# A change to a kernel

A Trainium2 kernel in Tile for eight cores. Each change is traced through the code before it is run; then its result is given, and at the end why.

## The inputs

From the reference program:

~~~python
kernel_name = 'mk_adj_resnorm_d1_adj_r2_b3974e'
_drawn_inputs = setup_float32
def setup_float32(seed: int=0):
    np.random.seed(seed)
    _w = jnp.asarray
    def _rec_inputs():
        import jax
        import jax.numpy as jnp
        _gk = jax.random.key(0)
        x = -0.0002928 + 1 * jax.random.normal(jax.random.fold_in(_gk, 1), (2048, 512), jnp.float32)
        _w = (1.0 + jnp.arange(2048, dtype=jnp.float32)) ** (-0.5)
        _w = _w / _w.mean()
        _pij = jnp.clip(0.00195312 * _w[:, None] * _w[None, :], 0.0, 1.0)
        _a = jax.random.uniform(jax.random.fold_in(_gk, 2), (2048, 2048)) < _pij
        _af = _a.astype(jnp.float32)
        adj = _af
        return (x, adj)
    x, adj = _rec_inputs()
    def _L0_gnn_setup():
        import jax, jax.numpy as jnp
        import numpy as np
        N = 2048
        D_IN = 512
        H = 16
        DH = D_IN // H
        ALPHA = 0.2
        MASK_VAL = -65500.0
        key = jax.random.key(0)
        ks = jax.random.split(key, 7)
        x = jax.random.normal(ks[0], (N, D_IN), dtype=jnp.float32)
        adj = jax.random.randint(ks[1], (N, N), 0, 2).astype(jnp.float32)
        s = 1.0 / np.sqrt(D_IN)
        W_seq = jax.random.normal(ks[2], (D_IN, D_IN), dtype=jnp.float32) * s
        a1 = jax.random.normal(ks[3], (DH,), dtype=jnp.float32) / np.sqrt(DH)
        a2 = jax.random.normal(ks[4], (DH,), dtype=jnp.float32) / np.sqrt(DH)
        W_out = jax.random.normal(ks[5], (D_IN, D_IN), dtype=jnp.float32) * s
        b_out = jax.random.normal(ks[6], (D_IN,), dtype=jnp.float32) * 0.01
        return {'x': x, 'adj': adj, 'W_seq': W_seq, 'a1': a1, 'a2': a2, 'W_out': W_out, 'b_out': b_out}
    _L0_gnn_all = _L0_gnn_setup()
    _L0_gnn_in = {k: v for k, v in _L0_gnn_all.items() if k in ('W_seq', 'a1', 'a2', 'W_out', 'b_out')}
    del _L0_gnn_all
    return {'x': x, 'adj': adj, 'L0_gnn_W_seq': _L0_gnn_in['W_seq'], 'L0_gnn_a1': _L0_gnn_in['a1'], 'L0_gnn_a2': _L0_gnn_in['a2'], 'L0_gnn_W_out': _L0_gnn_in['W_out'], 'L0_gnn_b_out': _L0_gnn_in['b_out']}
def setup_float32(seed=0):
    import zlib
    import numpy as np
    out = dict(_drawn_inputs(seed))
    spreads = {}
    factors = {'L0_gnn_b_out': 7.183}
    for name, (base, spread) in spreads.items():
        noise = np.random.default_rng([zlib.crc32(name.encode()), seed]).standard_normal(out[name].shape)
        drawn = base * np.exp(spread * noise) if base else spread * noise
        out[name] = jnp.asarray(drawn.astype(out[name].dtype))
    for name, factor in factors.items():
        out[name] = (out[name] * factor).astype(out[name].dtype)
    return out
def setup_inputs():
    return {k: jnp.asarray(v).astype(jnp.bfloat16) for k, v in setup_float32(0).items()}
~~~

## The kernel

This version passes the check below.

~~~python
import contextlib
import concourse.bass as bass
import concourse.tile as tile
from concourse import mybir
from concourse.libnrt import PhysicalAddress, get_dma_mask_from_physical, logical_to_physical_core_id
from concourse.masks import make_identity
A = mybir.AluOpType
ACT = mybir.ActivationFunctionType
AX = mybir.AxisListType
ET = mybir.EngineType
BF = mybir.dt.bfloat16
F32 = mybir.dt.float32
G8 = [list(range(8))]
NJ = 16
NI = 16
W33 = 33
BANKS = ((0, 6), (6, 11), (11, 16))
NACT = (0, 0, 2, 0, 2, 0, 2, 2, 0, 2, 2, 0, 2, 2, 0, 0)
SAFE = 20.0
HALVES = (0, 1, 2, 3, 5)
def bank(it):
    b = 0 if it < 6 else 1 if it < 11 else 2
    return b, it - BANKS[b][0]
def input_shard_spec():
    return {"L0_gnn_W_seq": (None, ("core_a", "core_b", "hbm"))}
def exact_attention(tc, xT, w, waf, wa, ident, adj, hid):
    nc = tc.nc
    with (
        tc.sbuf_pool(name="xone", bufs=1) as op,
        tc.sbuf_pool(name="xrow", bufs=2) as rp,
        tc.psum_pool(name="xps", bufs=2) as ps,
    ):
        lo = op.tile([128, 4, 4], BF, name="lo")
        for q in range(2):
            nc.vector.tensor_tensor(out=lo[:, :, q * 2:q * 2 + 2], in0=waf[:, q].rearrange("p (k h) -> p k h", h=2),
                                    in1=wa[:, :, q * 2:q * 2 + 2], op=A.subtract)
        parts = [(v, k) for v in (wa, lo) for k in range(4)]
        zero = op.tile([128, 128], BF, name="zero")
        nc.vector.memset(zero[:], 0.0)
        V = op.tile([128, NJ, 64], BF, name="V")
        s2 = op.tile([128, 2, 2048], F32, name="s2")
        s1 = op.tile([128, NI, 2], F32, name="s1")
        with tc.For_i(0, NJ, 1) as c:
            rows = bass.ds(c * 128, 128)
            pv = ps.tile([128, 512], F32, name="a")
            for k in range(4):
                nc.tensor.matmul(pv[:, 0:64], xT[:, k, rows], w[:, k, :], start=(k == 0), stop=(k == 3))
            nc.vector.tensor_copy(out=V[:, bass.ds(c, 1), :].rearrange("p c d -> p (c d)"), in_=pv[:, 0:64])
            sc = ps.tile([128, 512], F32, name="b")
            for n, (v, k) in enumerate(parts):
                nc.tensor.matmul(sc[:, 0:2], xT[:, k, rows], v[:, k, 0:2], start=(n == 0), stop=(n == 7))
            nc.vector.tensor_copy(out=s1[:, bass.ds(c, 1), :].rearrange("p c h -> p (c h)"), in_=sc[:, 0:2])
        for h in range(2):
            with tc.For_i(0, 2048, 512) as q:
                cols = bass.ds(q, 512)
                sc = ps.tile([128, 512], F32, name="a")
                for n, (v, k) in enumerate(parts):
                    nc.tensor.matmul(sc[:], v[:, k, 2 + h:3 + h].to_broadcast([128, 128]), xT[:, k, cols],
                                     start=(n == 0), stop=(n == 7))
                nc.vector.tensor_copy(out=s2[:, h, cols], in_=sc[:])
        with tc.For_i(0, NI, 1) as it, tc.For_i(0, 2, 1) as h:
            arow = rp.tile([128, 2048], BF, name="arow")
            nc.sync.dma_start(out=arow[:], in_=adj[bass.ds(it * 128, 128), :])
            z = rp.tile([128, 2048], F32, name="z")
            m = rp.tile([128, 4], F32, name="m")
            nc.vector.tensor_copy(out=m[:, 3:4], in_=s1[:, bass.ds(it, 1), bass.ds(h, 1)].rearrange("p c h -> p (c h)"))
            nc.vector.tensor_scalar(out=z[:], in0=s2[:, bass.ds(h, 1), :].rearrange("p h i -> p (h i)"),
                                    scalar1=m[:, 3:4], scalar2=None, op0=A.add)
            nc.vector.scalar_tensor_tensor(out=z[:], in0=z[:], scalar=0.2, in1=z[:], op0=A.mult, op1=A.max)
            nb = rp.tile([128, 2048], F32, name="nb")
            nc.vector.tensor_scalar(out=nb[:], in0=arow[:], scalar1=-1.0, scalar2=65500.0, op0=A.add, op1=A.mult)
            nc.vector.tensor_tensor(out=z[:], in0=z[:], in1=nb[:], op=A.add)
            nc.vector.tensor_reduce(out=m[:, 0:1], in_=z[:], axis=AX.X, op=A.max)
            nc.vector.tensor_scalar(out=m[:, 0:1], in0=m[:, 0:1], scalar1=-1.0, scalar2=None, op0=A.mult)
            P = rp.tile([128, 2048], BF, name="P")
            nc.scalar.activation(out=P[:], in_=z[:], func=ACT.Exp, bias=m[:, 0:1], scale=1.0, accum_out=m[:, 1:2])
            nc.vector.reciprocal(out=m[:, 2:3], in_=m[:, 1:2])
            o = ps.tile([128, 512], F32, name="b")
            nc.tensor.matmul(o[:, 0:32], zero[:], V[:, 0, 0:32], start=True, stop=False, skip_group_check=True)
            with tc.For_i(0, NJ, 1) as c:
                pt = ps.tile([128, 128], BF, name="c")
                nc.tensor.transpose(pt[:], P[:, bass.ds(c * 128, 128)], ident[:])
                PT = rp.tile([128, 128], BF, name="PT")
                nc.vector.tensor_copy(out=PT[:], in_=pt[:])
                nc.tensor.matmul(o[:, 0:32], PT[:], V[:, bass.ds(c, 1), bass.ds(h * 32, 32)].rearrange("p c d -> p (c d)"),
                                 start=False, stop=False, skip_group_check=True)
            nc.vector.tensor_scalar(out=hid[:, bass.ds(it, 1), bass.ds(h * 32, 32)].rearrange("p i d -> p (i d)"),
                                    in0=o[:, 0:32], scalar1=m[:, 2:3], scalar2=None, op0=A.mult)
def kernel(tc, ins, outs):
    nc = tc.nc
    x, adj = ins["x"], ins["adj"]
    out = outs[0]
    with (
        tc.sbuf_pool(name="const", bufs=1) as cp,
        tc.sbuf_pool(name="keep", bufs=1) as kp,
    ):
        w = cp.tile([128, 4, 64], BF, name="w")
        nc.scalar.dma_start(out=w[:], in_=ins["L0_gnn_W_seq"].rearrange("(k p) c -> p k c", p=128))
        a12 = cp.tile([128, 2, 32], BF, name="a12")
        nc.scalar.dma_start(out=a12[:, 0, :], in_=ins["L0_gnn_a1"][:].partition_broadcast(128))
        nc.scalar.dma_start(out=a12[:, 1, :], in_=ins["L0_gnn_a2"][:].partition_broadcast(128))
        nc.scalar.preload_act_table_set("natural_log_exp_and_others")
        wo = kp.tile([128, 4, 512], BF, name="wo")
        bo = cp.tile([1, 512], BF, name="bo")
        xn = kp.tile([128, 2, 512], BF, name="xn")
        hid = kp.tile([128, NI, 64], BF, name="hid")
        hall = kp.tile([128, 2, 8, 64], BF, name="hall")
        ones = cp.tile([128, 256], BF, name="ones")
        nc.vector.memset(ones[:], 1.0)
        ident = cp.tile([128, 128], BF, name="ident")
        make_identity(nc, ident[:])
        eps = cp.tile([128, 1], F32, name="eps")
        nc.gpsimd.memset(eps[:], 1e-5)
        with contextlib.ExitStack() as attention:
            bp = attention.enter_context(tc.sbuf_pool(name="big", bufs=1))
            main = contextlib.ExitStack()
            mpool = main.enter_context(tc.sbuf_pool(name="mm", bufs=6))
            ppool = main.enter_context(tc.sbuf_pool(name="pm", bufs=4))
            wk = main.enter_context(tc.psum_pool(name="work", bufs=2))
            xT = bp.tile([128, 4, 2048], BF, name="xT")
            aT = bp.tile([128, NJ, 2048], BF, name="aT")
            aO = bp.tile([128, NJ, 256], BF, name="aO")
            ih_ = [slice(0, 1024), slice(1024, 2048)]
            for k in range(0, 4, 2):
                nc.sync.dma_start_transpose(xT[:, k:k + 2, ih_[0]], x[ih_[0], k * 128:(k + 2) * 128])
            nc.sync.dma_start_transpose(aT[:, 0:2, ih_[0]], adj[ih_[0], 0:256])
            for k in range(0, 4, 2):
                nc.sync.dma_start_transpose(xT[:, k:k + 2, ih_[1]], x[ih_[1], k * 128:(k + 2) * 128])
            nc.sync.dma_start_transpose(aT[:, 0:2, ih_[1]], adj[ih_[1], 0:256])
            pid = nc.sync.partition_id()
            for c in range(2, NJ, 2):
                nc.sync.dma_start_transpose(aT[:, c:c + 2, :], adj[:, c * 128:(c + 2) * 128])
                if c == 10:
                    nc.sync.dma_start_transpose(aO[:], adj[bass.ds(pid * 256, 256), :])
            nc.sync.dma_start(out=wo[:], in_=ins["L0_gnn_W_out"].rearrange("(k p) c -> p k c", p=128))
            nc.sync.dma_start(out=bo[:], in_=ins["L0_gnn_b_out"][None, :])
            nc.sync.dma_start(out=xn[:], in_=x[bass.ds(pid * 256, 256), :].rearrange("(g p) f -> p g f", p=128))
            wa = cp.tile([128, 4, 4], BF, name="wa")
            prod = cp.tile([128, 2, 8, 32], F32, name="prod")
            waf = cp.tile([128, 2, 8], F32, name="waf")
            wv = w[:].rearrange("p k (h d) -> p (k h) d", d=32)
            for s in range(2):
                eng = nc.vector if s == 0 else nc.gpsimd
                eng.tensor_tensor(
                    out=prod[:, s], in0=wv, in1=a12[:, s, None, :].to_broadcast([128, 8, 32]), op=A.mult)
            for s in range(2):
                nc.vector.tensor_reduce(out=waf[:, s], in_=prod[:, s], axis=AX.X, op=A.add)
                nc.vector.tensor_copy(
                    out=wa[:, :, s * 2:(s + 1) * 2], in_=waf[:, s].rearrange("p (k h) -> p k h", h=2))
            R = bp.tile([128, 2, 2, 1024], BF, name="R")
            G = [cp.tile([128, 8, 2], F32, name=f"G{i}") for i in range(2)]
            nG = [cp.tile([128, 8, 2], F32, name=f"nG{i}") for i in range(2)]
            Fx = [cp.tile([128, 8, 2], F32, name=f"F{i}") for i in range(2)]
            VF = [bp.tile([128, 4, 2, W33], BF, name=f"VF{i}") for i in range(4)]
            VE = [bp.tile([128, 4, 2 * W33], BF, name=f"VE{i}") for i in range(4)]
            smax = cp.tile([128, 2], F32, name="smax")
            cu = cp.tile([128, 2 * W33], BF, name="cu")
            wide = cp.tile([128, 1], BF, name="wide")
            wide_i = cp.tile([1, 1], mybir.dt.int32, name="wide_i")
            emo = cp.tile([128, 2], F32, name="emo")
            em = cp.tile([128, 8, 2], F32, name="em")
            Us = bp.tile([128, NI, 2 * W33], BF, name="Us")
            rec = cp.tile([128, NI, 2], F32, name="rec")
            Ms, Ps = {}, {}
            def keyside_mm(ps, i, ks):
                for k in ks:
                    for c in range(8):
                        nc.tensor.matmul(ps[:, c, :], xT[:, k, (i * 8 + c) * 128:(i * 8 + c + 1) * 128], wa[:, k, :],
                                         start=(k == 0 and c == 0), stop=(k == 3), skip_group_check=True)
            def keyside_act(ps, i):
                nc.scalar.activation(out=G[i][:], in_=ps[:, :, 2:4], func=ACT.Exp, scale=0.8)
                nc.scalar.activation(out=Fx[i][:], in_=ps[:, :, 2:4], func=ACT.Exp, scale=0.2)
                nc.gpsimd.tensor_scalar(out=nG[i][:], in0=G[i][:], scalar1=-1.0, scalar2=None, op0=A.mult)
            def keyside_max(ps, i):
                nc.vector.tensor_reduce(out=smax[:, i:i + 1], in_=ps[:], axis=AX.XY, op=A.max,
                                        apply_absolute_value=True)
            def values_mm(pv, q):
                for c in range(4):
                    for k in range(4):
                        nc.tensor.matmul(pv[:, c].rearrange("p h d -> p (h d)"),
                                         xT[:, k, (q * 4 + c) * 128:(q * 4 + c + 1) * 128], w[:, k, :],
                                         start=(k == 0), stop=(k == 3))
            def values_dve(pv, q):
                fs = Fx[q // 2][:, (q % 2) * 4:(q % 2) * 4 + 4, :]
                nc.vector.tensor_tensor(out=VF[q][:, :, :, 0:32], in0=pv[:],
                                        in1=fs[:, :, :, None].to_broadcast([128, 4, 2, 32]), op=A.mult)
            def values_pool(q):
                sl = slice((q % 2) * 4, (q % 2) * 4 + 4)
                nc.gpsimd.tensor_copy(out=VF[q][:, :, :, 32], in_=Fx[q // 2][:, sl, :])
                nc.gpsimd.tensor_tensor(out=VE[q][:].rearrange("p c (h w) -> p c h w", w=W33), in0=VF[q][:],
                                        in1=G[q // 2][:, sl, :, None].to_broadcast([128, 4, 2, W33]), op=A.mult)
            def new_m(c):
                if c not in Ms:
                    Ms[c] = mpool.tile([128, 2, 2, 1024], BF, name="M")
                return Ms[c]
            def new_p(c):
                if c not in Ps:
                    Ps[c] = ppool.tile([128, 2, 2, 1024], BF, name="P")
                return Ps[c]
            def max_op(c, h, halves):
                M = new_m(c)
                o = M[:, :, h, :] if len(halves) == 2 else M[:, halves[0], h, :]
                r = R[:, :, h, :] if len(halves) == 2 else R[:, halves[0], h, :]
                if h < NACT[c]:
                    nc.scalar.activation(out=o, in_=r, func=ACT.Relu, bias=nG[c // 8][:, c % 8, h:h + 1], scale=1.0)
                else:
                    nc.vector.tensor_scalar(out=o, in0=r, scalar1=G[c // 8][:, c % 8, h:h + 1], scalar2=None, op0=A.max)
            def max_act(c, halves=(0, 1)):
                for h in range(NACT[c]):
                    max_op(c, h, halves)
            def max_dve(c, halves=(0, 1)):
                for h in (1, 0):
                    if h >= NACT[c]:
                        max_op(c, h, halves)
            def mask(eng, c, ih, hs):
                a, b = hs[0], hs[-1] + 1
                if b - a == 1:
                    eng.tensor_tensor(out=new_p(c)[:, ih, a, :], in0=Ms[c][:, ih, a, :], in1=aT[:, c, ih_[ih]], op=A.mult)
                else:
                    eng.tensor_tensor(out=new_p(c)[:, ih, a:b], in0=Ms[c][:, ih, a:b],
                                      in1=aT[:, c, None, ih_[ih]].to_broadcast([128, 2, 1024]), op=A.mult)
            RQ = [(1, 0), (1, 1), (0, 0), (0, 1)]
            def r_mm(rps, ih, n, ks):
                h, f = RQ[n]
                o = ih * 1024 + f * 512
                for k in ks:
                    nc.tensor.matmul(rps[n][:], wa[:, k, h:h + 1].to_broadcast([128, 128]), xT[:, k, o:o + 512],
                                     start=(k == 0), stop=(k == 3))
            def r_exp(rps, ih, n):
                h, f = RQ[n]
                nc.scalar.activation(out=R[:, ih, h, f * 512:(f + 1) * 512], in_=rps[n][:], func=ACT.Exp, scale=-0.8)
            with tc.manual_schedule(engines={ET.PE, ET.DVE, ET.Activation, ET.Pool}):
                with tc.psum_pool(name="pro", bufs=6) as pro:
                    dm = pro.tile([128, 512], F32, name="pp")
                    for _ in range(18):
                        nc.tensor.matmul(dm[:, 0:256], ones[:, 0:128], ones[:], start=True, stop=True)
                    rps = [pro.tile([128, 512], F32, name="pp") for _ in range(4)]
                    kps = wk.tile([128, 8, 4], F32, name="wkps")
                    for ks in ((0, 1), (2, 3)):
                        r_mm(rps, 0, 0, ks)
                        r_mm(rps, 0, 1, ks)
                        keyside_mm(kps, 0, ks)
                    for n in (2, 3):
                        r_mm(rps, 0, n, range(4))
                    r_exp(rps, 0, 0)
                    r_exp(rps, 0, 1)
                    keyside_act(kps, 0)
                    r_exp(rps, 0, 2)
                    r_exp(rps, 0, 3)
                    pv = wk.tile([128, 4, 2, 32], F32, name="wkps")
                    values_mm(pv, 0)
                    max_op(0, 1, (0,))
                    mask(nc.gpsimd, 0, 0, (1,))
                    keyside_max(kps, 0)
                    for c in HALVES[1:]:
                        if NACT[c] < 2:
                            max_op(c, 1, (0,))
                    mask(nc.gpsimd, 1, 0, (1,))
                    max_op(0, 0, (0,))
                    max_op(1, 0, (0,))
                    mask(nc.vector, 0, 0, (0,))
                    values_dve(pv, 0)
                    values_pool(0)
                    mask(nc.vector, 1, 0, (0,))
                    for c in HALVES[2:]:
                        if not NACT[c]:
                            max_op(c, 0, (0,))
                        max_act(c, (0,))
                    rps = [pro.tile([128, 512], F32, name="pp") for _ in range(4)]
                    kps1 = wk.tile([128, 8, 4], F32, name="wkps")
                    for n in range(4):
                        r_mm(rps, 1, n, (0, 1))
                    keyside_mm(kps1, 1, (0, 1))
                    for n in range(4):
                        r_mm(rps, 1, n, (2, 3))
                    keyside_mm(kps1, 1, (2, 3))
                    for n in range(4):
                        r_exp(rps, 1, n)
                    keyside_act(kps1, 1)
                with tc.psum_pool(name="acc", bufs=1, reuse_waits="tile") as accp:
                    Uacc = [accp.tile([128, n - m, 2, W33], F32, name=f"U{i}") for i, (m, n) in enumerate(BANKS)]
                    Aacc = [accp.tile([128, n - m, 2, W33], F32, name=f"A{i}") for i, (m, n) in enumerate(BANKS)]
                    def adj_ve(c):
                        n = NACT[c] * W33
                        for it in range(NI) if n else ():
                            b, o = bank(it)
                            nc.tensor.matmul(Aacc[b][:, o].rearrange("p h w -> p (h w)")[:, 0:n],
                                             aT[:, c, it * 128:(it + 1) * 128], VE[c // 4][:, c % 4, 0:n],
                                             start=False, stop=False, skip_group_check=True)
                    def acc_mm(acc, src, c, its, first):
                        for it in its:
                            b, o = bank(it)
                            for h in range(2):
                                nc.tensor.matmul(acc[b][:, o, h, :],
                                                 src[c][:, it // 8, h, (it % 8) * 128:(it % 8 + 1) * 128],
                                                 VF[c // 4][:, c % 4, h, :], start=(first and o == 0 and h == 0),
                                                 stop=False, skip_group_check=True)
                    half = [range(NI // 2), range(NI // 2, NI)]
                    def u_mm(c, its=range(NI)):
                        acc_mm(Uacc, Ms, c, its, c == 0)
                    def a_mm(c, its=range(NI)):
                        acc_mm(Aacc, Ps, c, its, c == 0)
                    for c in range(NJ):
                        last = c == NJ - 1
                        if c == 11:
                            dg = wk.tile([128, 2], F32, name="wkps")
                            for g in range(2):
                                for j in range(NJ):
                                    nc.tensor.matmul(dg[:, g:g + 1], aO[:, j, g * 128:(g + 1) * 128], ones[:, 0:1],
                                                     start=(j == 0), stop=(j == NJ - 1))
                        adj_ve(c)
                        if c == 0:
                            for e in range(4):
                                u_mm(e, half[0])
                            for e in range(2):
                                a_mm(e, half[0])
                        if c == 0:
                            for h in (1, 0):
                                for e in HALVES:
                                    if h >= NACT[e]:
                                        max_op(e, h, (1,))
                            for e in HALVES:
                                max_act(e, (1,))
                            keyside_max(kps1, 1)
                        for e in (c + 1,) if c < 11 else (12, 13) if c == 11 else (14, 15) if c == 12 else ():
                            if e not in HALVES:
                                max_act(e)
                                max_dve(e)
                        mask(nc.gpsimd, c, 1, (1,))
                        if c >= 2:
                            mask(nc.vector, c, 0, (0, 1))
                        if c == 11:
                            nc.vector.tensor_scalar(out=emo[:], in0=dg[:], scalar1=0.0, scalar2=None, op0=A.is_equal)
                        mask(nc.vector, c, 1, (0,))
                        if c in (1, 4, 6):
                            q = (1, 4, 6).index(c) + 1
                            pv = wk.tile([128, 4, 2, 32], F32, name="wkps")
                            values_mm(pv, q)
                            values_dve(pv, q)
                            values_pool(q)
                        if c < 4:
                            u_mm(c, half[1])
                        elif c < 12:
                            u_mm(c)
                        elif c == 12:
                            for j in range(12, NJ):
                                u_mm(j)
                            for it in range(NI):
                                b, o = bank(it)
                                nc.tensor.matmul(Uacc[b][:, o].rearrange("p h d -> p (h d)"), ones[:, 0:128], cu[:],
                                                 start=False, stop=False, skip_group_check=True)
                        if c >= 1:
                            a_mm(c - 1, half[1] if c <= 2 else range(NI))
                        if c == 6:
                            nc.vector.tensor_scalar(out=smax[:, 0:1], in0=smax[:, 0:1], scalar1=smax[:, 1:2],
                                                    scalar2=None, op0=A.max)
                            nc.vector.tensor_scalar(out=wide[:], in0=smax[:, 0:1], scalar1=SAFE, scalar2=None, op0=A.is_le)
                        if c == 7:
                            fl = wk.tile([1, 1], F32, name="wkps")
                            nc.tensor.matmul(fl[:], wide[:], ones[:, 0:1], start=True, stop=True)
                            nc.vector.tensor_scalar(out=wide_i[:], in0=fl[:], scalar1=128.0, scalar2=None, op0=A.is_lt)
                        if c == 9:
                            cps = wk.tile([128, 2 * W33], F32, name="wkps")
                            order = [j for j in sorted(range(NJ), key=lambda j: -NACT[j]) if NACT[j]]
                            for j in order:
                                n = NACT[j] * W33
                                nc.tensor.matmul(cps[:, 0:n], ones[:, 0:128], VE[j // 4][:, j % 4, 0:n],
                                                 start=(j == order[0]), stop=(j == order[-1]), skip_group_check=True)
                        if c == 10:
                            nc.gpsimd.memset(hall[:, 0, 0, 0:1], 0.0)
                            nc.gpsimd.memset(em[:], 0.0)
                        if c == 13:
                            with tc.collective(replica_groups=G8, shared_outs=[em[:]], sems=1) as cc:
                                cc.remote_dma_broadcast_einops(em[:], emo[:], remote_sem=cc.sems[0],
                                                               repeat="R p f -> S p R f")
                                cc.wait_inc(cc.sems[0], 16, acquire=[em[:]])
                        if c == 11:
                            nc.vector.tensor_scalar(out=cu[:], in0=cps[:], scalar1=1.0 / 64, scalar2=None, op0=A.mult)
                            nc.vector.scalar_tensor_tensor(out=cu[64:128], in0=cps[64:128], scalar=1.0 / 64,
                                                           in1=cu[64:128], op0=A.mult, op1=A.subtract)
                    for it in range(NI):
                        b, o = bank(it)
                        nc.scalar.activation(out=Us[:, it, :], in_=Uacc[b][:, o].rearrange("p h w -> p (h w)"),
                                             func=ACT.Copy, scale=em[:, it // 2, it % 2:it % 2 + 1])
                    for it in range(NI):
                        b, o = bank(it)
                        nc.tensor.matmul(Aacc[b][:, o].rearrange("p h w -> p (h w)"), ident[:], Us[:, it, :],
                                         start=False, stop=False, skip_group_check=True)
                    acc_mm(Aacc, Ps, NJ - 1, range(NI), False)
                    for _ in range(5):
                        dm = wk.tile([128, 512], F32, name="wkps")
                        nc.tensor.matmul(dm[:], ident[:], aT[:, 0, 0:512], start=True, stop=True)
                    for b, (m, n) in enumerate(BANKS):
                        nc.vector.reciprocal(out=rec[:, m:n], in_=Aacc[b][:, :, :, 32])
                        nc.vector.tensor_tensor(out=hid[:, m:n].rearrange("p i (h d) -> p i h d", d=32),
                                                in0=Aacc[b][:, :, :, 0:32],
                                                in1=rec[:, m:n, :, None].to_broadcast([128, n - m, 2, 32]), op=A.mult)
            main.close()
            flag = nc.values_load(wide_i[0:1, 0:1], min_val=0, max_val=1)
            with tc.If(flag != 0, preferred_fallthrough_block=False):
                exact_attention(tc, xT, w, waf, wa, ident, adj, hid)
        with (
            tc.sbuf_pool(name="tail", bufs=1, reuse_waits="tile") as bp,
            tc.psum_pool(name="fin", bufs=1, reuse_waits="tile") as dp_,
        ):
            yo = [bp.tile([128, 512], BF, name=f"yo{g}") for g in range(2)]
            po = [[dp_.tile([128, 256], F32, name=f"po{g}{f}") for f in range(2)] for g in range(2)]
            cs = [slice(0, 256), slice(256, 512)]
            for g in range(2):
                for f in range(2):
                    nc.tensor.matmul(po[g][f][:], ones[0:1, 0:128], bo[:, cs[f]], start=True, stop=False)
            with tc.collective(replica_groups=G8, shared_outs=[hall[:]], sems=1) as cc:
                inc = cc.remote_dma_broadcast_einops(hall[:], hid[:], remote_sem=cc.sems[0],
                                                     rearrange="R p (S g) f -> S p g R f", sizes={"g": 2})
                cc.wait_inc(cc.sems[0], 16, acquire=[hall[:]])
            pt = [dp_.tile([128, 4, 128], BF, name=f"pt{g}") for g in range(2)]
            hT = [bp.tile([128, 4, 128], BF, name=f"hT{g}") for g in range(2)]
            t = [bp.tile([128, 512], F32, name=f"t{g}") for g in range(2)]
            y = [bp.tile([128, 512], F32, name=f"y{g}") for g in range(2)]
            yb = [bp.tile([128, 512], BF, name=f"yb{g}") for g in range(2)]
            st = [bp.tile([128, 2, 6], F32, name=f"st{g}") for g in range(2)]
            mv = [bp.tile([128, 2], F32, name=f"mv{g}") for g in range(2)]
            rs = [bp.tile([128, 1], F32, name=f"rs{g}") for g in range(2)]
            def expo(g, f):
                nc.scalar.activation(out=t[g][:, cs[f]], in_=po[g][f][:], func=ACT.Exp)
            def relu_x(g, f):
                nc.vector.scalar_tensor_tensor(out=y[g][:, cs[f]], in0=po[g][f][:], scalar=0.0, in1=xn[:, g, cs[f]],
                                               op0=A.max, op1=A.add)
            def elu(g, f):
                nc.vector.scalar_tensor_tensor(out=yb[g][:, cs[f]], in0=t[g][:, cs[f]], scalar=1.0, in1=y[g][:, cs[f]],
                                               op0=A.min, op1=A.add)
            def stats(g, f):
                nc.vector.bn_stats(out=st[g][:, f, :], in_=yb[g][:, cs[f]])
            def aggr(g):
                nc.vector.bn_aggr(out=mv[g][:], in_=st[g][:])
            def rstd(g):
                nc.scalar.activation(out=rs[g][:], in_=mv[g][:, 1:2], func=ACT.Ln, bias=eps[:], scale=1.0)
                nc.scalar.activation(out=rs[g][:], in_=rs[g][:], func=ACT.Exp, scale=-0.5)
            def norm(g):
                nc.vector.tensor_scalar(out=yo[g][:], in0=yb[g][:], scalar1=mv[g][:, 0:1], scalar2=rs[g][:],
                                        op0=A.subtract, op1=A.mult)
            with tc.manual_schedule(engines={ET.DVE, ET.Activation, ET.PE}):
                for g in range(2):
                    for k in range(4):
                        nc.tensor.transpose(pt[g][:, k, :], hall[:, g, 2 * k:2 * k + 2, :].rearrange("p r f -> p (r f)"), ident[:])
                nc.vector.tensor_copy(out=hT[0][:], in_=pt[0][:])
                nc.scalar.copy(out=hT[1][:], in_=pt[1][:])
                for g in range(2):
                    for f in range(2):
                        for k in range(4):
                            nc.tensor.matmul(po[g][f][:], hT[g][:, k, :], wo[:, k, cs[f]], start=False,
                                             stop=(k == 3))
                for g in range(2):
                    relu_x(g, 0)
                    expo(g, 0)
                    relu_x(g, 1)
                    expo(g, 1)
                    if g:
                        norm(0)
                    elu(g, 0)
                    stats(g, 0)
                    elu(g, 1)
                    stats(g, 1)
                    aggr(g)
                    rstd(g)
                norm(1)
            ev = [bp.tile([128, 8, 512], BF, name=f"ev{g}") for g in range(2)]
            ov = out.rearrange("(r g p) f -> g p r f", g=2, r=8)
            parts = [(0, slice(0, 64)), (0, slice(64, 128)), (1, slice(0, 64)), (1, slice(64, 128))]
            with tc.collective(replica_groups=G8, shared_outs=[ev[0][:], ev[1][:]], sems=4) as cc:
                for arm in tc.SwitchCoreId([ET.Pool, ET.SP], n=128):
                    rank = arm.logical % 8
                    if rank:
                        dp = logical_to_physical_core_id(arm.logical - rank, 0)
                        dst = PhysicalAddress.from_phys(dp)
                        mask = get_dma_mask_from_physical(int(arm) % 128, dp)
                        for n, (g, ps) in enumerate(parts):
                            cc.remote_dma(ev[g][ps, rank, :], yo[g][ps, :], remote_sem=cc.sems[n], pid=dst.pnc,
                                          routing_id=dst.rid, dma_engine_mask=mask)
                    else:
                        cc.wait_entry_barrier(synchronizes=[ev[0][:], ev[1][:]])
                        tot = sum(
                            bin(get_dma_mask_from_physical(
                                logical_to_physical_core_id(arm.logical + r, 0), int(arm) % 128)).count("1")
                            for r in range(1, 8))
                        for n, (g, ps) in enumerate(parts):
                            if n % 2 == 0:
                                nc.sync.dma_start(out=ov[g][:, 0, :], in_=yo[g][:])
                            cc.wait_inc(cc.sems[n], tot, acquire=[ev[g][ps]])
                            nc.sync.dma_start(out=ov[g][ps, 1:8, :], in_=ev[g][ps, 1:8, :])
~~~

## The check

Each version is built for the chip and then run in the instruction-level simulator with its race detector on. The run must end, and the outputs must be finite and agree with the reference within bounds. A version can fail by a data race, a semaphore race, a deadlock, NaN or inf, wrong values, a read of memory that it has not written, or a refusal by the build. The simulator fills memory that was never written with NaN and refuses most reads of bytes that still belong to an earlier tile. Tile gives a tile its slot at its first write; tiles of one tag take their slots in the order in which the code first writes them, while other ready work may be reordered; a deadlock over slots is found when the kernel is built.

## Change 1, to the kernel above

~~~diff
--- before.py
+++ after.py
@@ -15,7 +15,7 @@
 NI = 16
 W33 = 33
 BANKS = ((0, 6), (6, 11), (11, 16))
-NACT = (0, 0, 2, 0, 2, 0, 2, 2, 0, 2, 2, 0, 2, 2, 0, 0)
+NACT = (0, 0, 2, 0, 2, 0, 2, 2, 0, 2, 2, 0, 2, 2, 1, 0)
 SAFE = 20.0
 HALVES = (0, 1, 2, 3, 5)
 def bank(it):
@@ -128,10 +128,9 @@
                 nc.sync.dma_start_transpose(xT[:, k:k + 2, ih_[1]], x[ih_[1], k * 128:(k + 2) * 128])
             nc.sync.dma_start_transpose(aT[:, 0:2, ih_[1]], adj[ih_[1], 0:256])
             pid = nc.sync.partition_id()
+            pid_act = nc.scalar.partition_id()
             for c in range(2, NJ, 2):
                 nc.sync.dma_start_transpose(aT[:, c:c + 2, :], adj[:, c * 128:(c + 2) * 128])
-                if c == 10:
-                    nc.sync.dma_start_transpose(aO[:], adj[bass.ds(pid * 256, 256), :])
             nc.sync.dma_start(out=wo[:], in_=ins["L0_gnn_W_out"].rearrange("(k p) c -> p k c", p=128))
             nc.sync.dma_start(out=bo[:], in_=ins["L0_gnn_b_out"][None, :])
             nc.sync.dma_start(out=xn[:], in_=x[bass.ds(pid * 256, 256), :].rearrange("(g p) f -> p g f", p=128))
@@ -219,6 +218,9 @@
                 else:
                     eng.tensor_tensor(out=new_p(c)[:, ih, a:b], in0=Ms[c][:, ih, a:b],
                                       in1=aT[:, c, None, ih_[ih]].to_broadcast([128, 2, 1024]), op=A.mult)
+            def mask_last(eng, cols):
+                eng.tensor_tensor(out=new_p(NJ - 1)[:, 1, 1, cols], in0=Ms[NJ - 1][:, 1, 1, cols],
+                                  in1=aT[:, NJ - 1, 1024 + cols.start:1024 + cols.stop], op=A.mult)
             RQ = [(1, 0), (1, 1), (0, 0), (0, 1)]
             def r_mm(rps, ih, n, ks):
                 h, f = RQ[n]
@@ -308,7 +310,10 @@
                                 for j in range(NJ):
                                     nc.tensor.matmul(dg[:, g:g + 1], aO[:, j, g * 128:(g + 1) * 128], ones[:, 0:1],
                                                      start=(j == 0), stop=(j == NJ - 1))
-                        adj_ve(c)
+                        if c > 2:
+                            adj_ve(c)
+                        if c == 3:
+                            adj_ve(2)
                         if c == 0:
                             for e in range(4):
                                 u_mm(e, half[0])
@@ -322,16 +327,23 @@
                             for e in HALVES:
                                 max_act(e, (1,))
                             keyside_max(kps1, 1)
+                        if c == 6:
+                            nc.scalar.dma_start_transpose(aO[:], adj[bass.ds(pid_act * 256, 256), :])
                         for e in (c + 1,) if c < 11 else (12, 13) if c == 11 else (14, 15) if c == 12 else ():
                             if e not in HALVES:
                                 max_act(e)
                                 max_dve(e)
-                        mask(nc.gpsimd, c, 1, (1,))
+                        if c < NJ - 1:
+                            mask(nc.gpsimd, c, 1, (1,))
+                        else:
+                            mask_last(nc.gpsimd, slice(0, 512))
                         if c >= 2:
                             mask(nc.vector, c, 0, (0, 1))
                         if c == 11:
                             nc.vector.tensor_scalar(out=emo[:], in0=dg[:], scalar1=0.0, scalar2=None, op0=A.is_equal)
                         mask(nc.vector, c, 1, (0,))
+                        if c == NJ - 1:
+                            mask_last(nc.vector, slice(512, 1024))
                         if c in (1, 4, 6):
                             q = (1, 4, 6).index(c) + 1
                             pv = wk.tile([128, 4, 2, 32], F32, name="wkps")
@@ -349,8 +361,8 @@
                                 b, o = bank(it)
                                 nc.tensor.matmul(Uacc[b][:, o].rearrange("p h d -> p (h d)"), ones[:, 0:128], cu[:],
                                                  start=False, stop=False, skip_group_check=True)
-                        if c >= 1:
-                            a_mm(c - 1, half[1] if c <= 2 else range(NI))
+                        if c >= 2:
+                            a_mm(c - 2, half[1] if c <= 3 else range(NI))
                         if c == 6:
                             nc.vector.tensor_scalar(out=smax[:, 0:1], in0=smax[:, 0:1], scalar1=smax[:, 1:2],
                                                     scalar2=None, op0=A.max)
@@ -382,6 +394,7 @@
                         b, o = bank(it)
                         nc.scalar.activation(out=Us[:, it, :], in_=Uacc[b][:, o].rearrange("p h w -> p (h w)"),
                                              func=ACT.Copy, scale=em[:, it // 2, it % 2:it % 2 + 1])
+                    a_mm(NJ - 2)
                     for it in range(NI):
                         b, o = bank(it)
                         nc.tensor.matmul(Aacc[b][:, o].rearrange("p h w -> p (h w)"), ident[:], Us[:, it, :],
@@ -390,11 +403,20 @@
                     for _ in range(5):
                         dm = wk.tile([128, 512], F32, name="wkps")
                         nc.tensor.matmul(dm[:], ident[:], aT[:, 0, 0:512], start=True, stop=True)
-                    for b, (m, n) in enumerate(BANKS):
+                    def recip(b):
+                        m, n = BANKS[b]
                         nc.vector.reciprocal(out=rec[:, m:n], in_=Aacc[b][:, :, :, 32])
+                    def scale(b):
+                        m, n = BANKS[b]
                         nc.vector.tensor_tensor(out=hid[:, m:n].rearrange("p i (h d) -> p i h d", d=32),
                                                 in0=Aacc[b][:, :, :, 0:32],
                                                 in1=rec[:, m:n, :, None].to_broadcast([128, n - m, 2, 32]), op=A.mult)
+                    recip(0)
+                    scale(0)
+                    recip(1)
+                    recip(2)
+                    scale(1)
+                    scale(2)
             main.close()
             flag = nc.values_load(wide_i[0:1, 0:1], min_val=0, max_val=1)
             with tc.If(flag != 0, preferred_fallthrough_block=False):
@@ -458,8 +480,8 @@
                     if g:
                         norm(0)
                     elu(g, 0)
+                    elu(g, 1)
                     stats(g, 0)
-                    elu(g, 1)
                     stats(g, 1)
                     aggr(g)
                     rstd(g)
~~~

### Trace

1. The hunks, in order.
 - `NACT[14]` goes from 0 to 1: chunk 14 head 0 moves to the Relu path, touching `max_op`, `adj_ve(14)` and the `cps` loop.
 - `pid_act` is added on the scalar engine; the SP transpose of `aO` at `c == 10` is removed.
 - `mask_last` is added: 512-column halves of P[15], `ih` 1, head 1.
 - `adj_ve` runs only for `c > 2`, with `adj_ve(2)` at `c == 3`.
 - The `aO` transpose is issued on the scalar queue at `c == 6`.
 - At `c == 15` the Pool mask is split between Pool and DVE.
 - `a_mm` lags by two chunks; `a_mm(14)` follows the `Us` loop.
 - Reciprocal and scale become functions in a new order.
 - `elu(g, 1)` moves before `stats(g, 0)`.

2. `NACT[14] = 1`: are both heads of M[14] written? At c = 12, `max_act(14)` runs h = 0 on ScalarE: `func=ACT.Relu, bias=nG[1][:, 6, 0:1]`. `max_dve(14)` visits h = 1 (1 >= 1, written on DVE) and h = 0 (0 >= 1 is false). Each head is written once, and both halves `ih` are covered. `nG[1]` is written by `keyside_act(kps1, 1)` in the prologue.

3. Is the Relu correction complete for that head? Relu(R−G) equals max(R,G)−G, so G·F·V must be added back. `adj_ve(14)` takes `VE[3][:, 2, 0:33]` and adds to columns 0:33 of the 66, which is head 0 under `(h w)`. `VE[3]` is written by `values_pool(3)` at c = 6, before its chunk 14 slice is read at c = 9 and c = 14.
 In `cps`, the stable sort by `-NACT[j]` gives order 2, 4, 6, 7, 9, 10, 12, 13, 14. The first matmul has n = 66 and `start=True`, so all 66 columns are overwritten and marked. Chunk 14 then adds 33 columns. It carries `stop=True` over 33 columns only; the Trainium skill says the last flag has no observable effect, and the call has `skip_group_check=True`. The sum read into `cu` is right for both heads.

4. M slots, six buffers. First writes run 0, 1, 2, 3, 5, 4, 6, 7, ..., 15. M[14] is the fifteenth and takes the slot of M[8]; M[15] takes that of M[9]. Readers of M[8] are its masks and `u_mm(8)` at c = 8; those of M[9] are at c = 9. Both precede c = 12. The first writer of M[14] is now ACT with DVE following in the same tile; Tile orders each against the release, and the two write disjoint heads.

5. `aO` on the scalar queue. Who writes it before PE reads it? `nc.scalar.dma_start_transpose(aO[:], ...)` is traced at c = 6; its only reader, `dg`, is at c = 11. The write precedes the read in code order, so the dependency is recorded. The shape is unchanged: [256, 2048] becomes [128, 16, 256], bf16, SBUF destination, issued from ACT. The Trainium skill allows the plain DMA transpose from SP or ACT, 2-byte, partition dimension a multiple of 16. The offset runs from 0 to 7·256 = 1792 for eight cores, and 1792 + 256 = 2048. `pid_act` is read on the scalar engine, the one that issues the DMA, and is defined before the manual schedule.

6. Two transposing streams now exist, SP and ACT. Can they be in flight together and corrupt each other? The Trainium skill warns that two transposing streams do so unless the later waits for the earlier's full completion count. There is no explicit wait in the code, but Tile serializes transposes across streams, and also against remote-DMA sends. All SP transposes are traced before the ACT one.
 Could this wait close a cycle? The SP transposes write `xT` and `aT`, single-buffer tiles with no earlier owner, so they wait for no compute. ACT waiting for them at c = 6 is a stall at most. The ACT instructions ahead of it need M[6], which needs only the slot of M[0]; its last readers are the masks and `u_mm(0, half[1])` at c = 0. No cycle.

7. Does the remote send of `emo` still come after `aO`? `emo` is computed from `dg` at c = 11, and the collective is at c = 13. The data chain is aO, dg, emo, send. It holds.

8. Start flags in Aacc with the new lag. Bits are cleared by `first and o == 0 and h == 0`, so at `it` 0, 6 and 11 of chunk 0.
 - c = 0: `a_mm(0, half[0])` covers `it` 0..7, starting banks 0 and 1; `a_mm(1, half[0])` follows.
 - c = 2: `a_mm(0, half[1])` covers 8..15, starting bank 2 at `it` 11.
 - c = 3: `adj_ve(3)` is empty, `adj_ve(2)` runs over all 16 `it`, then `a_mm(1, half[1])`.
 Does any accumulate reach bank 2 before its start, to be erased? `adj_ve(0)` and `adj_ve(1)` were empty since NACT is 0. `adj_ve(2)`, at c = 3, comes after the end of c = 2. PE keeps this order: the schedule is manual for PE and the Trainium skill says matmuls complete in program order. The move of `adj_ve(2)` is exactly what the lag requires. The unstarted columns of bank 1 (`it` 8..10) have cleared bits and are overwritten by chunk 0 first.

9. Is each chunk accumulated exactly once? c = 2 and c = 3 give half[1] of chunks 0 and 1, whose half[0] came at c = 0. c = 4 gives chunk 2 over all `it`; c = 15 gives chunk 13. Then `a_mm(NJ - 2)` gives 14 and the `acc_mm` call gives 15. The `adj_ve` calls are 2 once, then 4, 6, 7, 9, 10, 12, 13, 14. All are counted once.

10. P slots, four buffers, with the longer lag. P[c] is first written at iteration c (0 and 1 in the prologue). P[4] at c = 4 needs P[0], last read at c = 2. P[8] at c = 8 needs P[4], last read at c = 6. P[15] at c = 15 needs P[11], last read at c = 13. Every release lies two iterations earlier in code order, so no slot wait points forward.

11. `mask_last`. Pool writes `P[15][:, 1, 1, 0:512]` from `aT[:, 15, 1024:1536]`; DVE writes 512:1024 from `aT[:, 15, 1536:2048]`. The DVE calls `(0, (0, 1))` and `(1, (0,))` write the other three quarters. Together the tile is full before `acc_mm(Aacc, Ps, NJ - 1, ...)`. All operands are SBUF, legal for Pool; the two column ranges do not overlap.

12. The end of the accumulation. `a_mm(14)` is on PE after the ACT `Us` loop in text only; it reads P[14], whose masks are at c = 14. `recip(1)`, `recip(2)`, `scale(1)`, `scale(2)` write disjoint slices of `rec` and `hid`, each reciprocal before its scale. Their Aacc banks are separate tiles, and the reads follow the last PE writes by dependency. The name `scale` shadows nothing: later uses are keyword arguments.

13. The tail: `elu(g, 1)` writes `yb[g]` columns 256:512 while `stats(g, 0)` reads 0:256. `elu(g, 1)` needs `t` and `y` for f = 1, both issued earlier. The values are the same.

14. Weighing: no fault was met. The riskiest access is the `aO` transpose on a second stream, closed by Tile's serialization and by its trace position before `dg`. Next is the bank 2 start at `it` 11, closed by `if c == 3: adj_ve(2)`. What remains open is how the builder treats the scalar partition id and the ACT transpose inside the manual schedule, which nothing printed forbids. The forecast is a pass.

Verdict before the run: it passes the check (chance of passing: 87 in 100).

### Result

The version passed the check.

## Why change 1 passed

A near version read memory that it had not written, or went out of bounds:

~~~text
concourse.bass_interp.WorkerFailure: Worker process crashed during simulation: 1 (exit code 1), 2 (exit code 1), 3 (exit code 1), 4 (exit code 1), 5 (exit code 1), 6 (exit code 1), 7 (exit code 1), 8 (exit code 1)
Worker 1 raised RuntimeError: Attempt to read data for psum tensor A2_382 (id: 18) accessed memory that's potentially conflicting with
- pp_315 (line 271, id: 10)
(The other workers' errors are in this exception's `raised`, and on stderr.)
~~~

From that version to this one:

~~~diff
--- before.py
+++ after.py
@@ -311,5 +311,8 @@
                                     nc.tensor.matmul(dg[:, g:g + 1], aO[:, j, g * 128:(g + 1) * 128], ones[:, 0:1],
                                                      start=(j == 0), stop=(j == NJ - 1))
-                        adj_ve(c)
+                        if c > 2:
+                            adj_ve(c)
+                        if c == 3:
+                            adj_ve(2)
                         if c == 0:
                             for e in range(4):
~~~

The weakest point is the first write to `Aacc[2]`, query rows `it` 11 to 15. Its starting matmul is in `a_mm(0, half[1])`, at `it` 11, head 0. The diff delays that call: with `a_mm(c - 2, ...)` it runs at c = 2, after the place of `adj_ve(c)` in the same trip.

In the near version `adj_ve(2)`, the first non-empty call since `NACT[0]` and `NACT[1]` are 0, therefore ran with `start=False` on a bank that no start had reached. The message says so: reading `A2_382` met bytes of `pp_315`, a tile of the prologue pool. The message names only the tensors, but the reader is `adj_ve(2)`: the place of that call is all that differs between the two versions, since `adj_ve(0)` and `adj_ve(1)` are empty.

The passing version skips the call for c ≤ 2 and makes it at c = 3, after the start at c = 2. Before the change `a_mm(c - 1, ...)` put the start at c = 1, which protected the same line.

The deciding rule is in the Trainium skill's PSUM page: a matmul without `first_mm` adds where the bit is set, and a later `first_mm` clears the bits of the whole bank over the quadrants it writes. On a chip (not run) the near version's `adj_ve(2)` terms in that bank would then be overwritten by chunk 0.

The trace in hindsight. The forecast was right. Step 8 decided it: it asked whether an accumulate reaches bank 2 before its start, and closed it with `adj_ve(2)` at c = 3 after the start at c = 2.

Step 4 is false: "First writes run 0, 1, 2, 3, 5, 4, 6, 7". In code order the prologue first writes 0, 1, 3, 5 and only then 2, so the order is 0, 1, 3, 5, 2, 4, 6, 7. M[14] still takes the slot of M[8].

The pass settles the doubt of step 14 about the scalar partition id and the ACT transpose for the build and the simulator.

To carry over. When a change delays the matmul that starts a PSUM bank, find every accumulating matmul into that bank and check that each still follows the start, including those in a different helper whose trip did not move.
